# A change to a kernel

A Trainium2 kernel in raw Bass. Each change is traced through the code before it is run; then its result is given, and at the end why.

## The inputs

From the reference program:

~~~python
kernel_name = 'mk_vit_tower_cls_d1_tok_img768_r4_6a9a7d'
~~~

The reference program's inputs, by name, type and shape:

~~~text
x: float32 [32, 3, 84, 84]
cls_tok: float32 [1, 1, 192]
L0_tok_W: float32 [192, 3, 16, 16]
L0_tok_b: float32 [192]
L0_attn_W_attn: float32 [192, 576]
L0_attn_b_attn: float32 [576]
L0_attn_W_proj: float32 [192, 192]
L0_attn_b_proj: float32 [192]
L0_ffn_norm1_w: float32 [192]
L0_ffn_w_qkv: float32 [192, 1152]
L0_ffn_w_out: float32 [768, 192]
L0_ffn_norm2_w: float32 [192]
L0_ffn_w_router: float32 [192, 16]
L0_ffn_w_gate_up: float32 [16, 192, 768]
L0_ffn_w_down: float32 [16, 384, 192]
~~~

## The kernel

This version passes the check below. Parts that the changes do not touch are left out, as marked.

~~~python
from contextlib import ExitStack
import numpy as np
import concourse.bass as bass
from concourse import mybir
F32 = mybir.dt.float32
I32 = mybir.dt.int32
U32 = mybir.dt.uint32
ALU = mybir.AluOpType
ACT = mybir.ActivationFunctionType
AX = mybir.AxisListType
IMAGES, CH, SIDE, PATCH = 32, 3, 84, 16
GRID = SIDE // PATCH
S = GRID * GRID + 1
D = 192
C = 96
PK = CH * PATCH * PATCH // 128
IPT = 4
TILES = IMAGES // IPT
GT = 2
GROUPS = TILES // GT
GI = GT * IPT
CT = GI * S
H1, HD1 = 12, 16
HC = C // HD1
G, R, HD2 = 3, 4, 64
J = HD2 // 2
E, FF, TOPK = 16, 384, 2
TOKENS = IMAGES * S
SLOT_TILES = (TOPK * TOKENS + E * 127) // 128
PADS = (32 - S) * IPT * TILES
MOST = (TOKENS + 127) // 128
TABLE_TILES = E * MOST + 1 + (TOPK * PADS + 127) // 128
FEWEST = TOPK * TOKENS // 128
FIRST, AHEAD = 4, 8
STEPS = SLOT_TILES
LISTED = SLOT_TILES + 5
FLAT = TOKENS * D // 128
PIECES = 4
RT = TILES // 2
RANKS = 512 - 2 * RT * E
LATE_PARTS = 8
LN_EPS, RMS_EPS, MASKED = 1e-5, 1e-6, -1e30
PHASES, A_FIRST = 8, 3
LEAD = (("A", 0), ("B", 0), ("B", 1), ("B", 2))
FOLLOW = (("A", 1), ("A", 2), ("A", 3), ("B", 3))
_C = {}
_n = 0
for _name, _w in (("pos", D), ("who", 128), ("eye", 128), ("neghalf", 2 * GT), ("number", TILES), ("spare", TABLE_TILES),
                  ("mask1", S), ("mask2", S), ("head_of_row", HC),
                  ("group_of_row", G), ("turn", 4 * S), ("before", 128), ("ones", 128),
                  ("unrouted", 1), ("trash", TOPK * TILES), ("expert_slots", E), ("steps", MOST), ("less", E * E),
                  ("iota", E), ("tile_iota", LISTED)):
    _C[_name] = (_n, _w)
    _n += _w
NCONST = _n
NFIRST = _C["mask1"][0]
_F = {}
_n = 0
for _name, _w in (("bcls", D), ("wpatch", PK * D), ("wqkv1", 2 * 3 * D), ("wproj", 2 * D), ("small", 16),
                  ("bprow", D), ("wqk2", 2 * 5 * 2 * C), ("wv2", 2 * D), ("wout", 6 * D), ("wr", 2 * E),
                  ("w2row", D)):
    _F[_name] = (_n, _w)
    _n += _w
NFRONT = _n
GU0 = E * 3 * D
class Buffers:
    pass
def build_tower(nc, xp, fw, cst, wgu, wdn, moe_in, slots, resid, parts, out):
    ctx = ExitStack()
    with ctx:
        def sb(name, shape, dt=F32):
            return ctx.enter_context(nc.sbuf_tensor(name, shape, dt))
        def sem(name):
            return ctx.enter_context(nc.semaphore(name))
        big = sb("experts", [128, E * (3 * D + 4 * FF)])
        front = sb("front", [128, NFRONT])
        ct = sb("constants", [128, NCONST])
# ... lines 78 to 91 left out
        NR = 12 * GT
        mx = [sb("rowmax_a", [128, NR]), sb("rowmax_b", [128, NR])]
        sm = [sb("rowsum_a", [128, NR]), sb("rowsum_b", [128, NR])]
        rc = [sb("rowrecip_a", [128, NR]), sb("rowrecip_b", [128, NR])]
        ps = [ctx.enter_context(nc.psum_tensor(f"bank{i}", [128, 512], F32)) for i in range(8)]
        def const(name, rows=128):
            a, w = _C[name]
            return ct[0:rows, a:a + w]
        def fview(name, rows=128):
            a, w = _F[name]
            return front[0:rows, a:a + w]
        eye = const("eye")
# ... lines 104 to 116 left out
        at = [arena0]
        def carve(n, rows=128):
            a = at[0]
            at[0] += n
            assert at[0] <= arena_end
            return big[0:rows, a:a + n]
        def tokens(n=D):
            return carve(GT * n).rearrange("p (t n) -> p t n", t=GT)
        hand = [(tokens(), tokens(), tokens()) for _ in range(2)]
        def of_group(g, s):
            w = Buffers()
            w.s, w.ps = s, ps[4 * s:4 * s + 4]
            w.hB, w.zB, w.u = hand[g % 2]
            at[0] = (set0, set1)[s]
            return w
# ... lines 132 to 162 left out
        def patches(n):
            if n in (2, 3):
                return attended2[:, (n - 2) * PK * 128:(n - 1) * PK * 128]
            return xt[:, n % 2, :]
        set0 = set1 = at[0]
        A = [stage_a(g, 0, None) for g in range(1, GROUPS)]
        set1 = at[0]
        A = [stage_a(0, 1, by_key[:, :])] + A
        B = [stage_b(g, 1, probs2[:, :], by_key[:, :], attended2[:, :]) for g in range(GROUPS - 1)]
        B += [stage_b(3, 0, None, front[:, _F["wpatch"][0]:_F["small"][0]], xt_flat)]
        assert at[0] <= set1
        at = [0]
        def over(n, rows=128):
            a = at[0]
            at[0] += n
            assert at[0] <= NFRONT
            return front[0:rows, a:a + n]
        xy = over(STEPS * D)
        at = [0]
        def under(n, rows=128):
            a = at[0]
            at[0] += n
            assert at[0] <= G * GT * IPT * R * S
            return by_key[0:rows, a:a + n]
# ... lines 187 to 191 left out
        at = [0]
# ... lines 193 to 209 left out
        at = [0]
        def wide(n, rows=128):
            a = at[0]
            at[0] += n
            assert at[0] <= 2 * PK * 128
            return xt_flat[0:rows, a:a + n]
# ... lines 216 to 225 left out
        ei = sb("lists", [1, 3 * LISTED + 1], I32)
        first_in, consts_in, late_in, early_in = sem("first_in"), sem("consts_in"), sem("late_in"), sem("early_in")
        bias_in = sem("bias_in")
        patch_w_in, attn_w_in, rest_w_in = sem("patch_w_in"), sem("attn_w_in"), sem("rest_w_in")
        x_in = [sem(f"x_in{n}") for n in range(4)]
        pads_a = sem("pads_a")
        pads_set, fill_set, filled = sem("pads_set"), sem("fill_set"), sem("filled")
        base_done, base_ready, number_set = sem("base_done"), sem("base_ready"), sem("number_set")
        patch_done = sem("patch_done")
        h_ready, hb_ready = sem("h_ready"), sem("hb_ready")
        st_ready = [sem("st_ready_a"), sem("st_ready_b")]
        mom_ready = [sem("mom_ready_a"), sem("mom_ready_b")]
        ve_ready = [sem(f"ve_ready_{n}") for n in range(4)]
        rs_ready = [sem(f"rs_ready_{n}") for n in range(4)]
        z_ready = [sem("z_ready_a"), sem("z_ready_b")]
        zt_done, zt_ready = sem("zt_done"), sem("zt_ready")
        k_done, q_done, k_ready, q_ready = sem("k_done"), sem("q_done"), sem("k_ready"), sem("q_ready")
        v_done, v_a = sem("v_done"), sem("v_a")
        kbd_ready = sem("kbd_ready")
        s_done = [sem("s_done_a"), sem("s_done_b")]
        sm_ready = [sem("sm_ready_a"), sem("sm_ready_b")]
        max_ready = [sem("max_ready_a"), sem("max_ready_b")]
        sub_ready = [sem("sub_ready_a"), sem("sub_ready_b")]
        exp_ready = [sem("exp_ready_a"), sem("exp_ready_b")]
        sum_ready = [sem("sum_ready_a"), sem("sum_ready_b")]
        rc_ready = [sem("rc_ready_a"), sem("rc_ready_b")]
        pt_done, pt_ready = sem("pt_done"), sem("pt_ready")
        o_done, o_ready = sem("o_done"), sem("o_ready")
        ot_done, ot_ready = sem("ot_done"), sem("ot_ready")
        proj_done, h1_ready = sem("proj_done"), sem("h1_ready")
        sq_ready = sem("sq_ready")
        u_ready = [sem("u_ready_a"), sem("u_ready_b")]
        ut_done, ut_ready = sem("ut_done"), sem("ut_ready")
        v2_done, v2_ready = sem("v2_done"), sem("v2_ready")
        eo_done = sem("eo_done")
        rope_mul, rope_add = sem("rope_mul"), sem("rope_add")
        kbd2_ready = sem("kbd2_ready")
        p2_ready = sem("p2_ready")
        pt2_done, pbd_a, pbd_d = sem("pt2_done"), sem("pbd_a"), sem("pbd_d")
# ... lines 265 to 285 left out
        def tiles_used(eng):
            return eng.value_load(ei[0:1, 3 * LISTED:3 * LISTED + 1], min_val=1, max_val=SLOT_TILES)
        def load_late(eng, first, last):
            for n in range(first, last):
                if n < LATE_PARTS:
                    w = (E // 2) * 3 * D // LATE_PARTS
                    a = arena0 + n * w
                    eng.dma_start(big[:, a:a + w], wdn[:, a:a + w]).then_inc(late_in, 16)
                else:
                    w = (E // 2) * 4 * FF // (2 * LATE_PARTS)
                    a = (n - LATE_PARTS) * w
                    eng.dma_start(big[0:C, GU0 + a:GU0 + a + w], wgu[:, a:a + w]).then_inc(late_in, 16)
        def spread_values(copy, w, images, done):
            for i in images:
                for r in range(4):
                    last = copy(w.vbd[32 * r:32 * r + 32, :, i, :, r, :],
                                w.ps[0][32 * i:32 * i + 32, 0:GT * D]
                                .rearrange("p (t g r d) -> p t g r d", t=GT, g=G, r=4)[:, :, :, r, :])
            last.then_inc(done, 1)
        def stages(a_phases, b_phases, routing):
            phases = {"A": a_phases, "B": b_phases}
            for (stage, g), (other, other_g) in zip(LEAD, FOLLOW):
                for n in range(1, PHASES + 1):
                    turn = [(stage, g), (other, other_g)]
                    if stage == "B" and other == "A" and n == A_FIRST:
                        turn.reverse()
                    for what, group in turn:
                        phases[what][n - 1](group)
                        if (what, group) == LEAD[-1] and n in routing:
                            routing[n](0)
        def nothing(g):
            pass
        def piece(n):
            return slice(n * (FLAT // PIECES), (n + 1) * (FLAT // PIECES))
        def flat(rows):
            return rows.rearrange("a n -> (a n)").rearrange("(p m) -> p m", p=128)
        @block.sync
        def _(sp):
            def load_x(n):
                if n >= 4:
                    sp.wait_ge(patch_done, n - 1 if n >= 6 else n - 3)
                sp.dma_start(patches(n), xp[n]).then_inc(x_in[n % 4], 16)
            def load_front(name, last, done):
                a, b = _F[name][0], sum(_F[last])
                sp.dma_start(front[:, a:b], fw[:, a:b]).then_inc(done, 16)
# ... lines 331 to 339 left out
            def tokens_to_dram(g):
                sp.wait_ge(u_ready[1], g + 1)
                for i in range(IPT):
                    sp.dma_start(real_rows[i][:, g * GT:g * GT + GT, :],
                                 B[g].u[32 * i:32 * i + S, :, :]).then_inc(tokens_out[g % 2], 16)
# ... lines 345 to 394 left out
        def _(pool):
# ... lines 396 to 401 left out
            pool.wait_ge(fill_set, 2)
            pool.tensor_copy(empty[:, :, 1].bitcast(I32), const("spare")).then_inc(fill_set, 1)
            pool.iota(empty[:, :, 2].bitcast(I32), [[1, TABLE_TILES]], base=TOPK * TOKENS,
                      channel_multiplier=TABLE_TILES).then_inc(fill_set, 1)
            for k in range(TOPK):
                pool.tensor_copy(pay[:, k, :, 1].bitcast(I32), const("number")).then_inc(fill_set, 1)
                pool.tensor_scalar(pay[:, k, :, 2].bitcast(I32), const("number"), float(k * TOKENS), None, ALU.add)\
                    .then_inc(fill_set, 1)
            def pads(w):
                pool.memset(w.p2[:, :, :, :, S:32], 0.0)
                pool.memset(w.ot2a, 0.0)
                pool.memset(w.ot2b, 0.0)
                pool.memset(w.pbd, 0.0).then_inc(pads_set, 1)
            def rstd(g, n):
                s, cols = ((0, GT), (0, 2 * GT), None, (1, GT))[n]
                pool.wait_ge(ve_ready[n], g + 1)
                pool.tensor_tensor(rs[s][:, 0:cols], ve[s][:, 0:cols], const("neghalf")[:, 0:cols], ALU.pow)\
                    .then_inc(rs_ready[n], 1)
            def a1(g):
                w = A[g]
                rstd(g, 0)
            def a2(g):
                w = A[g]
                if g == 0:
                    pool.wait_ge(bias_in, 16)
                pool.wait_ge(z_ready[0], g + 1)
                pool.tensor_tensor(w.h, w.h, bprow.unsqueeze(1).to_broadcast([128, GT, D]), ALU.add).then_inc(hb_ready, 1)
            def a3(g):
                if g == 1:
                    pool.memset(B[0].p2[:, :, :, :, S:32], 0.0)
                    pool.wait_ge(patch_done, 4)
                    pool.memset(B[0].ot2a, 0.0)
                    pool.memset(B[0].ot2b, 0.0)
            def a6(g):
                if g == 0:
                    pool.wait_ge(o_done, 1)
                    pool.memset(B[0].pbd, 0.0).then_inc(pads_set, 1)
            def a8(g):
                w = A[g]
                rstd(g, 1)
            def b1(g):
                w = B[g]
                if B[g].s == 0:
                    pool.wait_ge(patch_done, TILES)
                    pool.wait_ge(proj_done, GROUPS)
                    pool.wait_ge(u_ready[0], GROUPS)
                    pads(B[g])
            def b2(g):
                w = B[g]
                for n in range(5):
                    pool.wait_ge(rope_mul, g * 5 + (n + 1))
                    to = w.kr if n == 0 else w.qr[:, :, :, n - 1, :]
                    pool.tensor_tensor(to, w.tmp[:, n % 2, :, 0], w.tmp[:, n % 2, :, 1], ALU.add).then_inc(rope_add, 1)
                    if n == 0:
                        pool.wait_ge(rope_add, g * 5 + 1)
# ... lines 457 to 462 left out
            def b6(g):
                w = B[g]
                rstd(g, 3)
                pool.wait_ge(x2_ready, g * 2 + 2)
                pool.tensor_tensor(hsum[:, bass.ds(g * GT, GT), :], w.hB, w.zB, ALU.add).then_inc(hsum_ready, 1)
            def scatter(q):
                pool.wait_ge(filled, 16)
                pool.wait_ge(fill_set, 4 + 2 * TOPK)
                pool.wait_ge(gates_set, TOPK * (q + 1))
                pool.wait_ge(idx_ready, q + 1)
                for t in range(RT * q, RT * q + RT):
                    for k in range(TOPK):
                        pool.indirect_dma_start(slots, bass.IndirectOffsetOnAxis(sidx[:, k, t:t + 1], 0),
                                                pay[:, k, t, :], None).then_inc(scattered, 16)
            stages([a1, a2, a3, nothing, nothing, a6, nothing, a8],
                   [b1, b2, nothing, nothing, nothing, b6, nothing, nothing], {7: scatter})
# ... lines 479 to 484 left out
            def gather(j):
                pool.wait_ge(entry_in[j], 16)
                pool.indirect_dma_start(xy[:, j * D:j * D + D], None, moe_in,
                                        bass.IndirectOffsetOnAxis(entry[:, j * 3 + 1:j * 3 + 2].bitcast(I32), 0)
                                        ).then_inc(gathered, 16)
            def scatter_y(j):
                pool.wait_ge(y_ready, j + 1)
                pool.indirect_dma_start(parts, bass.IndirectOffsetOnAxis(entry[:, j * 3 + 2:j * 3 + 3].bitcast(I32), 0),
                                        xy[:, j * D:j * D + D], None).then_inc(y_out, 16)
            def step(j):
                scatter_y(j)
                if j + AHEAD < STEPS:
                    if j < FEWEST:
                        pool.wait_ge(gathered, (j + AHEAD) * 16)
                        gather(j + AHEAD)
                    else:
                        with pool.If(used >= j + AHEAD):
                            pool.wait_ge(gathered, (j + AHEAD) * 16)
                            gather(j + AHEAD)
# ... lines 504 to 513 left out
        def _(act):
            act.dma_start(ct[:, 0:NFIRST], cst[:, 0:NFIRST]).then_inc(first_in, 16)
            act.dma_start(ct[:, NFIRST:], cst[:, NFIRST:]).then_inc(consts_in, 16)
            def a2(g):
                w = A[g]
                act.wait_ge(zt_done, g + 1)
                act.activation(w.fTa, w.ps[1][0:C, :], ACT.Copy).then_inc(zt_ready, 1)
# ... lines 521 to 535 left out
            def a4(g):
                w = A[g]
                act.wait_ge(sub_ready[0], g + 1)
                act.activation(w.s3, w.s3, ACT.Exp, scale=HD1 ** -0.5).then_inc(exp_ready[0], 1)
            def a5(g):
                w = A[g]
                act.wait_ge(pt_done, g * 2 + 1)
                act.activation(w.pT[:, 0:512], w.ps[3][:, :], ACT.Copy).then_inc(pt_ready, 1)
                act.wait_ge(pt_done, g * 2 + 2)
                act.activation(w.pT[:, 512:768], w.ps[0][:, 0:256], ACT.Copy).then_inc(pt_ready, 1)
            def a7(g):
                w = A[g]
                act.wait_ge(ot_done, g + 1)
                for c in range(2):
                    act.activation(w.fTa[:, 256 * c:256 * c + 256], w.ps[2][0:C, 256 * c:256 * c + 256], ACT.Identity,
                                   bias=small[:, 4 + c:5 + c]).then_inc(ot_ready, 1)
            def b1(g):
                w = B[g]
                act.wait_ge(ut_done, g + 1)
                for c in range(2):
                    act.activation(w.fTb[:, 256 * c:256 * c + 256], w.ps[0][0:C, 256 * c:256 * c + 256], ACT.Identity,
                                   scale=small[:, 6 + c:7 + c]).then_inc(ut_ready, 1)
            def b2(g):
                w = B[g]
                act.wait_ge(v2_done, g + 1)
                act.activation(w.v2.rearrange("p t n -> p (t n)"), w.ps[1][:, 0:GT * D], ACT.Copy).then_inc(v2_ready, 1)
            def b3(g):
                w = B[g]
                act.wait_ge(sub_ready[1], g + 1)
                act.activation(w.sc[0:104, :], w.sc[0:104, :], ACT.Exp, scale=HD2 ** -0.5).then_inc(exp_ready[1], 1)
            def b4(g):
                w = B[g]
                act.wait_ge(pads_set, 1 if B[g].s else 2)
                act.wait_ge(pt2_done, g * 2 + 1)
                for i in range(IPT):
                    rows = slice(32 * i, 32 * i + 32)
                    last = act.activation(w.pbd[rows, 0:2, :, i, :].rearrange("p g t n -> p (g t) n"),
                                          w.ps[2][rows, 0:4 * 104].rearrange("p (a n) -> p a n", a=4), ACT.Copy)
                last.then_inc(pbd_a, 1)
            def b5(g):
                w = B[g]
                act.wait_ge(pv2_done, g * 3 + 1)
                act.activation(w.ot2a[:, :, 0, :].rearrange("p r (i q) -> p r i q", i=IPT)[:, :, :, 0:S],
                               w.ps[0][:, 0:IPT * R * S].rearrange("p (i r q) -> p r i q", i=IPT, r=R),
                               ACT.Copy).then_inc(ot2_a, 1)
                act.wait_ge(pv2_done, g * 3 + 3)
                for t in range(GT):
                    last = act.activation(w.ot2b[:, :, t, :].rearrange("p r (i q) -> p r i q", i=IPT)[:, :, :, 0:S],
                                          w.ps[2][:, CT * t:CT * t + CT].rearrange("p (i r q) -> p r i q", i=IPT, r=2),
                                          ACT.Copy)
                last.then_inc(ot2_a, 1)
            def b6(g):
                w = B[g]
                for t in range(GT):
                    act.wait_ge(x2_ready, g * 2 + (t + 1))
                    act.activation(w.u[:, t, :], w.zB[:, t, :], ACT.Square,
                                   accum_out=ms[:, t:t + 1]).then_inc(sq_ready, 1)
            def b7(g):
                w = B[g]
                act.wait_ge(mt_done, g + 1)
                act.activation(w.fTb, w.ps[1][0:C, :], ACT.Copy).then_inc(mt_ready, 1)
            def gate_exp(q):
                act.wait_ge(gap_ready, q + 1)
                act.activation(eg[:, :], gap[:, :], ACT.Exp).then_inc(eg_ready, 1)
            def copy_ranks(q):
                act.wait_ge(ranks_done, q + 1)
                act.activation(ranks[:, :], ps[5][:, RANKS:], ACT.Copy).then_inc(ranks_read, 1)
# ... lines 603 to 613 left out
            def copy_x(j):
                act.wait_ge(xtr_done, j + 1)
                act.activation(xT, ps[6][0:C, 0:256], ACT.Copy).then_inc(xT_ready, 1)
            def silu(j):
                act.wait_ge(gate_done, j + 1)
                act.activation(sg, ps[0][:, 0:FF], ACT.Silu).then_inc(sg_ready, 1)
            def copy_h(j):
                act.wait_ge(htr_done, j + 1)
                act.activation(hT, ps[4][:, 0:FF], ACT.Copy).then_inc(hT_ready, 1)
            def step(j):
                copy_h(j - 1)
                silu(j)
                copy_x(j + 1)
# ... lines 627 to 644 left out
        def _(dve):
            def layer_stats(g, n, src, ready):
                for t in range(GT):
                    dve.wait_ge(ready, g + 1)
                    dve.bn_stats(st6[:, t, :], src[:, t, :]).then_inc(st_ready[n], 1)
                dve.wait_ge(st_ready[n], g * GT + GT)
                for t in range(GT):
                    last = dve.bn_aggr(mom[:, t, :], st6[:, t, :])
                last.then_inc(mom_ready[n], 1)
                dve.wait_ge(mom_ready[n], g + 1)
                last = dve.tensor_scalar(ve[0][:, 0:GT], mom[:, :, 1], LN_EPS, None, ALU.add)
                if n:
                    last = dve.tensor_scalar(ve[0][:, GT:2 * GT], mom[:, :, 1], 1.0 + RMS_EPS, RMS_EPS * LN_EPS,
                                             ALU.mult, ALU.add)
                last.then_inc(ve_ready[n], 1)
                dve.wait_ge(rs_ready[n], g + 1)
            def normalise(src, to, first, ready):
                for t in range(GT):
                    last = dve.tensor_scalar(to[:, t, :], src[:, t, :], mom[:, t, 0:1], rs[0][:, first + t:first + t + 1],
                                             ALU.subtract, ALU.mult)
                last.then_inc(ready, 1)
            def softmax(g, n, w, rows):
                mask = const("mask1" if n == 0 else "mask2", rows)
                s3 = w.s3
                for t in range(GT):
                    dve.wait_ge(s_done[n], g * GT + (t + 1))
                    bank = w.ps[(1 if n == 0 else 0) + t]
                    dve.tensor_tensor(s3[:, 12 * t:12 * t + 12, :],
                                      bank[0:rows, 0:12 * S].rearrange("p (h k) -> p h k", h=12),
                                      mask.unsqueeze(1).to_broadcast([rows, 12, S]), ALU.add).then_inc(sm_ready[n], 1)
                dve.wait_ge(sm_ready[n], g * GT + GT)
                dve.tensor_reduce(mx[w.s][0:rows, :], s3, AX.X, ALU.max).then_inc(max_ready[n], 1)
                dve.wait_ge(max_ready[n], g + 1)
                dve.tensor_tensor(s3, s3, mx[w.s][0:rows, :].unsqueeze(2).to_broadcast([rows, NR, S]),
                                  ALU.subtract).then_inc(sub_ready[n], 1)
                dve.wait_ge(exp_ready[n], g + 1)
                dve.tensor_reduce(sm[w.s][0:rows, :], s3, AX.X, ALU.add).then_inc(sum_ready[n], 1)
                dve.wait_ge(sum_ready[n], g + 1)
                dve.reciprocal(rc[w.s][0:rows, :], sm[w.s][0:rows, :]).then_inc(rc_ready[n], 1)
                dve.wait_ge(rc_ready[n], g + 1)
            dve.wait_ge(first_in, 16)
            dve.wait_ge(base_done, 1)
            dve.tensor_tensor(base[:, :], ps[0][:, 0:D], const("pos"), ALU.add).then_inc(base_ready, 1)
            dve.wait_ge(base_ready, 1)
            def a1(g):
                w = A[g]
                dve.wait_ge(patch_done, g * GT + GT)
                if g > 0:
                    dve.wait_ge(z_ready[0], g)
                if g >= 2:
                    dve.wait_ge(h1_ready, g)
                dve.tensor_tensor(w.h, w.ps[0][:, 0:GT * D].rearrange("p (t n) -> p t n", t=GT),
                                  base[:, :].unsqueeze(1).to_broadcast([128, GT, D]), ALU.add).then_inc(h_ready, 1)
                layer_stats(g, 0, w.h, h_ready)
                normalise(w.h, w.z, 0, z_ready[0])
            def a3(g):
                w = A[g]
                if g == 0:
                    dve.wait_ge(consts_in, 16)
                for c in range(2):
                    dve.wait_ge(k_ready, g * 2 + (c + 1))
                    last = dve.tensor_tensor(
                        w.kbd[:, c], w.k1[:, c].unsqueeze(2).to_broadcast([C, GI, HC, S]),
                        const("head_of_row", C).unsqueeze(1).unsqueeze(3).to_broadcast([C, GI, HC, S]), ALU.mult)
                last.then_inc(kbd_ready, 1)
            def a4(g):
                w = A[g]
                softmax(g, 0, w, 128)
            def a6(g):
                w = A[g]
                dve.wait_ge(o_done, g + 1)
                dve.tensor_tensor(w.o1.rearrange("p t (h d) -> p (t h) d", h=H1),
                                  w.ps[1][:, 0:GT * D].rearrange("p (h d) -> p h d", d=HD1),
                                  rc[w.s][:, :].unsqueeze(2).to_broadcast([128, NR, HD1]), ALU.mult).then_inc(o_ready, 1)
            def a8(g):
                w = A[g]
# ... lines 721 to 724 left out
                dve.tensor_tensor(w.hB, w.ps[3][:, 0:GT * D].rearrange("p (t n) -> p t n", t=GT), w.h,
                                  ALU.add).then_inc(h1_ready, 1)
                layer_stats(g, 1, w.hB, h1_ready)
                if g >= 2:
# ... lines 729 to 732 left out
            def b2(g):
                w = B[g]
                for n in range(5):
                    dve.wait_ge(eo_done, g * 5 + (n + 1))
                    if n >= 2:
                        dve.wait_ge(rope_add, g * 5 + (n - 1))
                    eo = w.ps[(2, 3, 0)[n % 3]][0:C, 0:2 * CT].rearrange("p (e i q) -> p e i q", e=2, i=GI)
                    turn = const("turn", C).rearrange("p (m e q) -> p m e q", m=2, e=2)
                    for m in range(2):
                        last = dve.tensor_tensor(w.tmp[:, n % 2, m], eo,
                                                 turn[:, m].unsqueeze(2).to_broadcast([C, 2, GI, S]), ALU.mult)
                    last.then_inc(rope_mul, 1)
            def b3(g):
                w = B[g]
                softmax(g, 1, w, 104)
                dve.wait_ge(pads_set, 1 if B[g].s else 2)
                for t in range(GT):
                    last = dve.tensor_tensor(
                        w.p2[:, t, :, :, 0:S],
                        w.sc[0:104, t * 12 * S:(t + 1) * 12 * S].rearrange("p (i g k) -> p g i k", i=IPT, g=G),
                        rc[w.s][0:104, 12 * t:12 * t + 12].rearrange("p (i g) -> p g i", i=IPT).unsqueeze(3)
                        .to_broadcast([104, G, IPT, S]), ALU.mult)
                last.then_inc(p2_ready, 1)
            def b4(g):
                w = B[g]
                dve.wait_ge(pt2_done, g * 2 + 2)
                for i in range(IPT):
                    rows = slice(32 * i, 32 * i + 32)
                    last = dve.tensor_copy(w.pbd[rows, 2, :, i, :], w.ps[3][rows, 0:2 * 104].rearrange("p (a n) -> p a n", a=2))
                last.then_inc(pbd_d, 1)
            def b5(g):
                w = B[g]
                dve.wait_ge(pv2_done, g * 3 + 2)
                dve.tensor_copy(w.ot2a[:, :, 1, :].rearrange("p r (i q) -> p r i q", i=IPT)[:, :, :, 0:S],
                                w.ps[1][:, 0:IPT * R * S].rearrange("p (i r q) -> p r i q", i=IPT, r=R)).then_inc(ot2_d, 1)
            def b6(g):
                w = B[g]
                for t in range(GT):
                    dve.wait_ge(wo_done, g * GT + (t + 1))
                    dve.tensor_tensor(w.zB[:, t, :], w.ps[(3, 0)[t]][:, 0:D], w.zB[:, t, :], ALU.add).then_inc(x2_ready, 1)
                dve.wait_ge(sq_ready, g * GT + GT)
                dve.tensor_scalar(ve[1][:, :], ms[:, :], 1.0 / D, RMS_EPS, ALU.mult, ALU.add).then_inc(ve_ready[3], 1)
                dve.wait_ge(rs_ready[3], g + 1)
                for t in range(GT):
                    last = dve.scalar_tensor_tensor(w.u[:, t, :], w.zB[:, t, :], rs[1][:, t:t + 1], w2row,
                                                    ALU.mult, ALU.mult)
                last.then_inc(u_ready[1], 1)
            def b8(g):
                w = B[g]
                dve.wait_ge(lg_done, g + 1)
                dve.tensor_copy(lg[:, bass.ds(g * (GT * E), GT * E)], w.ps[2][:, 0:GT * E]).then_inc(lg_ready, 1)
            done = [0]
            def then(ins):
                done[0] += 1
                ins.then_inc(r_dve, 1)
                dve.wait_ge(r_dve, done[0])
            def choose(q):
# ... lines 790 to 794 left out
                then(last)
                dve.tensor_tensor(gap[:, :], top[:, tiles, 1], top[:, tiles, 0], ALU.subtract).then_inc(gap_ready, 1)
                for t in ts:
                    last = dve.max_index(topi[:, t, :], top[:, t, :], lg[:, t * E:(t + 1) * E])
# ... lines 799 to 801 left out
                then(dve.tensor_tensor(oh[:, :, :, :].rearrange("p k t e -> p (k t) e"),
                                       const("iota").unsqueeze(1).to_broadcast([128, TOPK * RT, E]),
                                       topf[:, :, :].rearrange("p k t -> p (k t)").unsqueeze(2)
                                       .to_broadcast([128, TOPK * RT, E]), ALU.is_equal))
                dve.tensor_tensor(ohs[:, :, :], oh[:, 0], oh[:, 1], ALU.add).then_inc(ohs_ready, 1)
            def place(q):
                tiles = slice(RT * q, RT * q + RT)
# ... lines 809 to 825 left out
                dve.tensor_tensor(sidx[:, :, tiles], slot[:, :].rearrange("p (k t) -> p k t", k=TOPK),
                                  const("trash").rearrange("p (k t) -> p k t", k=TOPK)[:, :, tiles],
                                  ALU.add).then_inc(idx_ready, 1)
            stages([a1, nothing, a3, a4, nothing, a6, nothing, a8], [nothing, b2, b3, b4, b5, b6, nothing, b8],
                   {1: choose, 5: place})
# ... lines 831 to 855 left out
            def gated(j):
                dve.wait_ge(up_done, j + 1)
                dve.wait_ge(sg_ready, j + 1)
                dve.tensor_tensor(hh, ps[2][:, 0:FF], sg, ALU.mult).then_inc(hh_ready, 1)
            def scaled_y(j):
                dve.wait_ge(y_done, j + 1)
                dve.tensor_scalar(xy[:, bass.ds(j * D, D)], ps[5][:, 0:D], entry[:, bass.ds(j * 3, 1)], None,
                                  ALU.mult).then_inc(y_ready, 1)
# ... lines 864 to 874 left out
            for n in range(PIECES):
                cols = piece(n)
                dve.wait_ge(piece_in[n], 32)
                dve.tensor_tensor(halves[1][:, cols], halves[1][:, cols], flat_h[:, cols], ALU.add).then_inc(piece_sum, 1)
                dve.wait_ge(piece_sum, n + 1)
                dve.tensor_tensor(halves[0][:, cols], halves[0][:, cols], halves[1][:, cols], ALU.add).then_inc(piece_ready, 1)
        @block.tensor
        def _(pe):
            mm = pe.matmul
            def turned(bank, src):
                for t in range(GT):
                    for c in range(2):
                        last = pe.transpose(bank[0:C, 256 * c + 128 * t:256 * c + 128 * t + 128],
                                            src[:, t, C * c:C * c + C], eye)
                return last
            def real(fT, c):
                return fT[:, 256 * c:256 * c + 256].rearrange("p (i q) -> p i q", q=32)[:, :, 0:S]
            def keep_busy(bank, count):
                for _ in range(count):
                    mm(bank[:, 0:96], eye, eye[:, 0:96], start=True, stop=True)
            def a1(g):
                w = A[g]
                if g >= 2:
                    pe.wait_ge(pt_ready, g * 2)
                for t in range(GT):
                    n = g * GT + t
                    pe.wait_ge(x_in[n % 4], (n // 4 + 1) * 16)
                    for k in range(PK):
                        last = mm(w.ps[0][:, D * t:D * t + D], patches(n)[:, 128 * k:128 * k + 128], wpatch[:, k, :],
                                  start=(k == 0), stop=(k == PK - 1))
                    last.then_inc(patch_done, 1)
            def a2(g):
                w = A[g]
                if g == 0:
                    keep_busy(w.ps[3], 13)
                pe.wait_ge(z_ready[0], g + 1)
                turned(w.ps[1], w.z).then_inc(zt_done, 1)
            def a3(g):
# ... lines 913 to 915 left out
                pe.wait_ge(zt_ready, g + 1)
                for c in range(2):
                    for k in range(2):
                        last = mm(w.ps[2][0:C, CT * c:CT * c + CT], wqkv1[:, k, D + C * c:D + C * c + C], real(w.fTa, k),
                                  start=(k == 0), stop=(k == 1))
                last.then_inc(k_done, 1)
                for t in range(GT):
                    for k in range(2):
                        last = mm(w.ps[0][:, D * t:D * t + D], w.fTa[:, 256 * k + 128 * t:256 * k + 128 * t + 128],
                                  wqkv1[:, k, 2 * D:3 * D], start=(k == 0), stop=(k == 1))
                last.then_inc(v_done, 1)
                if g >= 2:
                    pe.wait_ge(h1_ready, g)
                for c in range(2):
                    for k in range(2):
                        last = mm(w.ps[3][0:C, 256 * c:256 * c + 256], wqkv1[:, k, C * c:C * c + C],
                                  w.fTa[:, 256 * k:256 * k + 256], start=(k == 0), stop=(k == 1))
                last.then_inc(q_done, 1)
            def a4(g):
                w = A[g]
                pe.wait_ge(q_ready, g * 2 + 2)
                if g == 0:
                    keep_busy(w.ps[1], 9)
                pe.wait_ge(kbd_ready, g + 1)
                for t in range(GT):
                    for i in range(IPT):
                        for c in range(2):
                            last = mm(w.ps[1 + t][32 * i:32 * i + 32, HC * S * c:HC * S * (c + 1)],
                                      w.q1[:, c, 128 * t + 32 * i:128 * t + 32 * i + 32],
                                      w.kbd[:, c, IPT * t + i].rearrange("p h k -> p (h k)"), start=True, stop=True,
                                      tile_position=(0, 32 * i))
                    last.then_inc(s_done[0], 1)
            def a5(g):
                w = A[g]
                keep_busy(w.ps[3], (4, 12, 0, 0)[g])
                pe.wait_ge(exp_ready[0], g + 1)
                pe.wait_ge(v_a, g + 1)
                for n in range(G):
                    for t in range(GT):
                        a = (12 * t + 4 * n) * 32
                        last = pe.transpose(w.ps[(3, 3, 0)[n]][:, 256 * (n % 2) + 128 * t:256 * (n % 2) + 128 * t + 128],
                                            w.scp[:, a:a + 128], eye)
                    if n:
                        last.then_inc(pt_done, 1)
            def a6(g):
                w = A[g]
                pe.wait_ge(pt_ready, g * 2 + 2)
                for t in range(GT):
                    for i in range(IPT):
                        for n in range(G):
                            a = 256 * n + 128 * t + 32 * i
                            last = mm(w.ps[1][32 * i:32 * i + 32, D * t + 64 * n:D * t + 64 * n + 64], w.pT[:, a:a + 32],
                                      w.vbd[:, t, i, n].rearrange("p r d -> p (r d)"), start=True, stop=True,
                                      tile_position=(0, 32 * i))
                last.then_inc(o_done, 1)
            def a7(g):
                w = A[g]
                pe.wait_ge(o_ready, g + 1)
                turned(w.ps[2], w.o1).then_inc(ot_done, 1)
            def a8(g):
                w = A[g]
                pe.wait_ge(ot_ready, g * 2 + 2)
                for t in range(GT):
                    for k in range(2):
                        last = mm(w.ps[3][:, D * t:D * t + D], w.fTa[:, 256 * k + 128 * t:256 * k + 128 * t + 128],
                                  wproj[:, k, :], start=(k == 0), stop=(k == 1))
                last.then_inc(proj_done, 1)
            def b1(g):
                w = B[g]
                keep_busy(w.ps[0], (9, 0, 10, 0)[g])
                pe.wait_ge(u_ready[0], g + 1)
                turned(w.ps[0], w.u).then_inc(ut_done, 1)
            def b2(g):
# ... lines 989 to 991 left out
                for t in range(GT):
                    for k in range(2):
                        last = mm(w.ps[1][:, D * t:D * t + D], w.fTb[:, 256 * k + 128 * t:256 * k + 128 * t + 128],
                                  wv2[:, k, :], start=(k == 0), stop=(k == 1))
                last.then_inc(v2_done, 1)
                if g in (1, 2):
                    pe.wait_ge(lg_ready, g)
                for n in range(5):
                    if n >= 3:
                        pe.wait_ge(rope_mul, g * 5 + (n - 2))
                    for e in range(2):
                        for k in range(2):
                            last = mm(w.ps[(2, 3, 0)[n % 3]][0:C, CT * e:CT * e + CT], wqk2[:, k, (n + 4) % 5, e, :],
                                      real(w.fTb, k), start=(k == 0), stop=(k == 1))
                    last.then_inc(eo_done, 1)
            def b3(g):
                w = B[g]
                pe.wait_ge(rope_add, g * 5 + 5)
                pe.wait_ge(kbd2_ready, g + 1)
                pe.wait_ge(v2_ready, g + 1)
                if g == 2:
                    pe.wait_ge(ranks_read, 1)
                for t in range(GT):
                    for i in range(IPT):
                        for e in range(2):
                            last = mm(w.ps[t][0:104, G * S * i:G * S * (i + 1)],
                                      w.qr[:, e, IPT * t + i].rearrange("p r q -> p (r q)"),
                                      w.kbd2[:, e, IPT * t + i].rearrange("p g k -> p (g k)"),
                                      start=(e == 0), stop=(e == 1))
                    last.then_inc(s_done[1], 1)
            def b4(g):
                w = B[g]
                keep_busy(w.ps[3], (20, 20, 4, 17)[g])
                pe.wait_ge(p2_ready, g + 1)
                for n in range(G):
                    for t in range(GT):
                        a = (n % 2) * GT * 104 + 104 * t
                        last = pe.transpose(w.ps[(2, 2, 3)[n]][:, a:a + 104], w.p2[:, t, n].rearrange("p i k -> p (i k)"),
                                            eye[0:104, 0:104])
                    if n:
                        last.then_inc(pt2_done, 1)
            def b5(g):
                w = B[g]
                pe.wait_ge(pbd_a, g + 1)
                pe.wait_ge(pbd_d, g + 1)
                for t in range(GT):
                    for n in range(2):
                        last = mm(w.ps[t][64 * n:64 * n + 64, 0:IPT * R * S], w.v2[:, t, 64 * n:64 * n + 64],
                                  w.pbd[:, n, t].rearrange("p i n -> p (i n)"), start=True, stop=True,
                                  tile_position=(0, 64 * n))
                    last.then_inc(pv2_done, 1)
                for t in range(GT):
# ... lines 1044 to 1048 left out
            def b6(g):
                w = B[g]
                pe.wait_ge(ot2_a, g * 2 + 2)
                pe.wait_ge(ot2_d, g + 1)
                for t in range(GT):
                    for k in range(6):
                        last = mm(w.ps[(3, 0)[t]][:, 0:D], w.ot2a[:, k, t, :] if k < R else w.ot2b[:, k - R, t, :],
                                  wout[:, k, :], start=(k == 0), stop=(k == 5))
                    last.then_inc(wo_done, 1)
            def b7(g):
                w = B[g]
                keep_busy(w.ps[1], (7, 7, 0, 11)[g])
                pe.wait_ge(u_ready[1], g + 1)
                turned(w.ps[1], w.u).then_inc(mt_done, 1)
            def b8(g):
                w = B[g]
                pe.wait_ge(mt_ready, g + 1)
                for t in range(GT):
                    for k in range(2):
                        last = mm(w.ps[2][:, E * t:E * t + E], w.fTb[:, 256 * k + 128 * t:256 * k + 128 * t + 128],
                                  wr[:, k, :], start=(k == 0), stop=(k == 1))
                last.then_inc(lg_done, 1)
            pe.wait_ge(first_in, 16)
            pe.wait_ge(patch_w_in, 16)
            mm(ps[0][:, 0:D], const("who", 2), bcls, start=True, stop=True).then_inc(base_done, 1)
            pe.wait_ge(base_ready, 1)
            def ranks(q):
                if q:
                    keep_busy(ps[5], 8)
                pe.wait_ge(ohs_ready, q + 1)
                if q == 0:
                    pe.wait_ge(v2_ready, 3)
                flat = ohs[:, :, :].rearrange("p t e -> p (t e)")
                mm(ps[5][:, RANKS:RANKS + RT * E], const("before"), flat, start=True, stop=True)
                mm(ps[5][:, RANKS + RT * E:RANKS + 2 * RT * E], const("ones"), flat,
                   start=True, stop=True).then_inc(ranks_done, 1)
            stages([a1, a2, a3, a4, a5, a6, a7, a8], [b1, b2, b3, b4, b5, b6, b7, b8], {2: ranks})
            ranks(1)
            def x_turn(j):
                pe.wait_ge(gathered, j * 16 + 16)
                for c in range(2):
                    last = pe.transpose(ps[6][0:C, 128 * c:128 * c + 128], xy[:, j * D + C * c:j * D + C * c + C], eye)
                last.then_inc(xtr_done, 1)
            def gate_or_up(e, half, done):
                for k in range(2):
                    last = mm(ps[2 * half][:, 0:FF], xT[:, 128 * k:128 * k + 128],
                              big[0:C, bass.ds(e * (4 * FF) + (GU0 + 2 * FF * k + FF * half), FF)],
                              start=(k == 0), stop=(k == 1))
                last.then_inc(done, 1)
            def h_turn(j):
                pe.wait_ge(hh_ready, j + 1)
                for k in range(3):
                    last = pe.transpose(ps[4][:, 128 * k:128 * k + 128], hh[:, 128 * k:128 * k + 128], eye)
                last.then_inc(htr_done, 1)
            def down(j, first=False):
                e = pe.value_load(ei[0:1, bass.ds(j, 1)], min_val=0, max_val=E - 1)
                pe.wait_ge(hT_ready, j + 1)
                if not first:
                    pe.wait_ge(y_ready, j)
                for k in range(3):
                    last = mm(ps[5][:, 0:D], hT[:, 128 * k:128 * k + 128],
                              big[:, bass.ds(e * (3 * D) + D * k, D)], start=(k == 0), stop=(k == 2))
                last.then_inc(y_done, 1)
            def step(j, prior=True, first=False):
                e = pe.value_load(ei[0:1, bass.ds(j + LISTED, 1)], min_val=0, max_val=E - 1)
                with pe.If(e < E // 2):
                    pe.wait_ge(late_in, 16 * 3 * LATE_PARTS)
                if prior:
                    h_turn(j - 1)
                pe.wait_ge(xT_ready, j + 1)
                gate_or_up(e, 0, gate_done)
                gate_or_up(e, 1, up_done)
                x_turn(min(j + 1, STEPS - 1))
                if prior:
                    down(j - 1, first)
# ... lines 1124 to 1141 left out
def table_of_constants():
    t = np.zeros((128, NCONST), np.float32)
    def put(name, a):
        a = np.asarray(a, np.float32)
        at, w = _C[name]
        t[:a.shape[0], at:at + w] = a.reshape(a.shape[0], w)
    row = np.arange(128)
    q = row % 32
    j = np.arange(D)
    i = np.arange(S - 1, dtype=np.float32)[:, None]
    angle = i / np.power(np.float32(10000.0), ((2 * (j // 2)).astype(np.float32) / np.float32(D)))
    pos = np.sin(angle + np.where(j % 2 == 1, np.float32(np.pi / 2), np.float32(0.0)).astype(np.float32))
    full = np.zeros((128, D), np.float32)
    for b in range(IPT):
        full[32 * b + 1:32 * b + S] = pos
    put("pos", full)
    key = np.arange(S)[None, :]
    put("mask1", np.where(key <= q[:, None], 0.0, MASKED))
    put("mask2", np.where(key <= (row[:104] % S)[:, None], 0.0, MASKED))
    put("head_of_row", row[:C, None] // HD1 == np.arange(HC))
    put("group_of_row", row[:C, None] // J == np.arange(G))
    inv = (1.0 / np.power(np.float32(10000.0), np.arange(0, HD2, 2, dtype=np.float32) / np.float32(HD2))).astype(np.float32)
    f = np.arange(S, dtype=np.float32)[None, :] * inv[row[:C] % J][:, None]
    put("turn", np.stack([np.cos(f), -np.sin(f), np.sin(f), np.cos(f)], 1))
    put("eye", np.eye(128))
    put("before", row[:, None] < row[None, :])
    put("ones", np.ones((128, 128)))
    put("unrouted", (99.0 * (q >= S))[:, None])
    trash = np.zeros((128, TOPK, TILES))
    pads = np.flatnonzero(q >= S)
    trash[pads] = (E * MOST + 1) * 128 + np.arange(TOPK * PADS).reshape(len(pads), TOPK, TILES)
    put("trash", trash)
    put("expert_slots", np.broadcast_to(MOST * 128 * np.arange(E), (128, E)))
    put("steps", np.broadcast_to(128.0 * np.arange(MOST), (128, MOST)))
    less = (np.arange(E)[None, :] < np.arange(E)[:, None]).reshape(1, -1)
    put("less", np.broadcast_to(less, (128, E * E)))
    put("iota", np.broadcast_to(np.arange(E), (128, E)))
    put("tile_iota", np.broadcast_to(np.arange(LISTED), (128, LISTED)))
    put("neghalf", np.full((128, 2 * GT), -0.5))
    put("who", np.stack([(q >= 1) & (q < S), q == 0]))
# ... lines 1182 to 1184 left out
def kernel(x, cls_tok, L0_tok_W, L0_tok_b, L0_attn_W_attn, L0_attn_b_attn, L0_attn_W_proj, L0_attn_b_proj,
# ... lines 1186 to 1196 left out
    def put(name, a):
        at, w = _F[name]
        fw[:a.shape[0], at:at + w] = a.reshape(a.shape[0], w)
    def chunks(a, n):
        return a.reshape(n, a.shape[0] // n, -1).transpose(1, 0, 2)
# ... lines 1202 to 1215 left out
    at = _F["small"][0]
    fw[:C, at:at + 8] = cols
    at = _F["bcls"][0]
# ... lines 1219 to 1226 left out
    args = [nc.dram_tensor(n, a.shape, F32, kind="ExternalInput").ap() for n, a in arrays.items()]
    moe_in = nc.dram_tensor("moe_in", (TOKENS + 128, D), F32, kind="Internal").ap()
    slots = nc.dram_tensor("slots", (TABLE_TILES * 128, 3), F32, kind="Internal").ap()
    resid = nc.dram_tensor("resid", (TOKENS, D), F32, kind="Internal").ap()
    parts = nc.dram_tensor("parts", (TOPK * TOKENS + TABLE_TILES * 128, D), F32, kind="Internal").ap()
    out = nc.dram_tensor("out", (TOKENS, D), F32, kind="ExternalOutput").ap()
# ... lines 1233 to 1236 left out
~~~

## The check

Each version is built for the chip and then run in the instruction-level simulator with its race detector on. The run must end, and the outputs must be finite and agree with the reference within bounds. A version can fail by a data race, a semaphore race, a deadlock, NaN or inf, wrong values, a read of memory that it has not written, or a refusal by the build. The simulator fills memory that was never written with NaN and refuses most reads of bytes that still belong to an earlier tile.

## Change 1, to the kernel above

~~~diff
--- before.py
+++ after.py
@@ -46,7 +46,7 @@
 _C = {}
 _n = 0
 for _name, _w in (("pos", D), ("who", 128), ("eye", 128), ("neghalf", 2 * GT), ("number", TILES), ("spare", TABLE_TILES),
-                  ("mask1", S), ("mask2", S), ("head_of_row", HC),
+                  ("mask1", S), ("same_query", 104), ("head_of_row", HC),
                   ("group_of_row", G), ("turn", 4 * S), ("before", 128), ("ones", 128),
                   ("unrouted", 1), ("trash", TOPK * TILES), ("expert_slots", E), ("steps", MOST), ("less", E * E),
                   ("iota", E), ("tile_iota", LISTED)):
@@ -243,7 +243,6 @@
         v_done, v_a = sem("v_done"), sem("v_a")
         kbd_ready = sem("kbd_ready")
         s_done = [sem("s_done_a"), sem("s_done_b")]
-        sm_ready = [sem("sm_ready_a"), sem("sm_ready_b")]
         max_ready = [sem("max_ready_a"), sem("max_ready_b")]
         sub_ready = [sem("sub_ready_a"), sem("sub_ready_b")]
         exp_ready = [sem("exp_ready_a"), sem("exp_ready_b")]
@@ -664,19 +663,19 @@
                                              ALU.subtract, ALU.mult)
                 last.then_inc(ready, 1)
             def softmax(g, n, w, rows):
-                mask = const("mask1" if n == 0 else "mask2", rows)
                 s3 = w.s3
+                banks = [w.ps[(1 if n == 0 else 0) + t][0:rows, 0:12 * S].rearrange("p (h k) -> p h k", h=12)
+                         for t in range(GT)]
                 for t in range(GT):
                     dve.wait_ge(s_done[n], g * GT + (t + 1))
-                    bank = w.ps[(1 if n == 0 else 0) + t]
-                    dve.tensor_tensor(s3[:, 12 * t:12 * t + 12, :],
-                                      bank[0:rows, 0:12 * S].rearrange("p (h k) -> p h k", h=12),
-                                      mask.unsqueeze(1).to_broadcast([rows, 12, S]), ALU.add).then_inc(sm_ready[n], 1)
-                dve.wait_ge(sm_ready[n], g * GT + GT)
-                dve.tensor_reduce(mx[w.s][0:rows, :], s3, AX.X, ALU.max).then_inc(max_ready[n], 1)
-                dve.wait_ge(max_ready[n], g + 1)
-                dve.tensor_tensor(s3, s3, mx[w.s][0:rows, :].unsqueeze(2).to_broadcast([rows, NR, S]),
-                                  ALU.subtract).then_inc(sub_ready[n], 1)
+                    dve.tensor_reduce(mx[w.s][0:rows, 12 * t:12 * t + 12], banks[t], AX.X, ALU.max)\
+                       .then_inc(max_ready[n], 1)
+                for t in range(GT):
+                    dve.wait_ge(max_ready[n], g * GT + (t + 1))
+                    last = dve.tensor_tensor(s3[:, 12 * t:12 * t + 12, :], banks[t],
+                                             mx[w.s][0:rows, 12 * t:12 * t + 12].unsqueeze(2).to_broadcast([rows, 12, S]),
+                                             ALU.subtract)
+                last.then_inc(sub_ready[n], 1)
                 dve.wait_ge(exp_ready[n], g + 1)
                 dve.tensor_reduce(sm[w.s][0:rows, :], s3, AX.X, ALU.add).then_inc(sum_ready[n], 1)
                 dve.wait_ge(sum_ready[n], g + 1)
@@ -931,18 +930,26 @@
                         last = mm(w.ps[3][0:C, 256 * c:256 * c + 256], wqkv1[:, k, C * c:C * c + C],
                                   w.fTa[:, 256 * k:256 * k + 256], start=(k == 0), stop=(k == 1))
                 last.then_inc(q_done, 1)
+            def mask_keys(bank, rows, queries, at):
+                mm(bank[rows, 0:12 * S].rearrange("p (h k) -> p h k", h=12), queries,
+                   const("mask1", queries.shape[0]).unsqueeze(1).to_broadcast([queries.shape[0], 12, S]),
+                   start=True, stop=False, tile_position=at)
             def a4(g):
                 w = A[g]
                 pe.wait_ge(q_ready, g * 2 + 2)
                 if g == 0:
-                    keep_busy(w.ps[1], 9)
+                    pe.wait_ge(consts_in, 16)
+                    keep_busy(w.ps[1], 5)
+                for t in range(GT):
+                    for i in range(IPT):
+                        mask_keys(w.ps[1 + t], slice(32 * i, 32 * i + 32), eye[0:32, 0:32], (0, 32 * i))
                 pe.wait_ge(kbd_ready, g + 1)
                 for t in range(GT):
                     for i in range(IPT):
                         for c in range(2):
                             last = mm(w.ps[1 + t][32 * i:32 * i + 32, HC * S * c:HC * S * (c + 1)],
                                       w.q1[:, c, 128 * t + 32 * i:128 * t + 32 * i + 32],
-                                      w.kbd[:, c, IPT * t + i].rearrange("p h k -> p (h k)"), start=True, stop=True,
+                                      w.kbd[:, c, IPT * t + i].rearrange("p h k -> p (h k)"), start=False, stop=(c == 1),
                                       tile_position=(0, 32 * i))
                     last.then_inc(s_done[0], 1)
             def a5(g):
@@ -1012,12 +1019,14 @@
                 if g == 2:
                     pe.wait_ge(ranks_read, 1)
                 for t in range(GT):
+                    mask_keys(w.ps[t], slice(0, 104), const("same_query", S), None)
+                for t in range(GT):
                     for i in range(IPT):
                         for e in range(2):
                             last = mm(w.ps[t][0:104, G * S * i:G * S * (i + 1)],
                                       w.qr[:, e, IPT * t + i].rearrange("p r q -> p (r q)"),
                                       w.kbd2[:, e, IPT * t + i].rearrange("p g k -> p (g k)"),
-                                      start=(e == 0), stop=(e == 1))
+                                      start=False, stop=(i == IPT - 1 and e == 1))
                     last.then_inc(s_done[1], 1)
             def b4(g):
                 w = B[g]
@@ -1157,7 +1166,7 @@
     put("pos", full)
     key = np.arange(S)[None, :]
     put("mask1", np.where(key <= q[:, None], 0.0, MASKED))
-    put("mask2", np.where(key <= (row[:104] % S)[:, None], 0.0, MASKED))
+    put("same_query", np.arange(S)[:, None] == (row[:104] % S)[None, :])
     put("head_of_row", row[:C, None] // HD1 == np.arange(HC))
     put("group_of_row", row[:C, None] // J == np.arange(G))
     inv = (1.0 / np.power(np.float32(10000.0), np.arange(0, HD2, 2, dtype=np.float32) / np.float32(HD2))).astype(np.float32)
~~~

### Trace

1. The diff, hunk by hunk.
- Constants: `mask2` (S = 26 columns) becomes `same_query` (104 columns), at the same place in `_C` after `mask1`. `NCONST` grows by 78.
- Semaphores: `sm_ready` goes.
- DVE `softmax`: the mask add goes. Two `tensor_reduce` calls now read the score banks into halves of `mx`, then two subtracts read the banks and write `s3`. `max_ready` counts 2 per group.
- PE `mask_keys` is new. `a4` writes the mask into `w.ps[1]`, `w.ps[2]` before `kbd_ready`, and its score matmuls become `start=False`. `a4` at g = 0 waits on `consts_in`, and `keep_busy` drops to 5.
- PE `b3`: the mask goes into `w.ps[0]`, `w.ps[1]`, and scores use `start=False`.
- Host table: `same_query` is filled instead of `mask2`.

2. Constants. Columns before `mask1`: 192 + 128 + 128 + 4 + 8 + 116 = 576 = `NFIRST`. `mask1` and `same_query` therefore both lie in `ct[:, NFIRST:]`, which the second ACT DMA brings in with `consts_in`. The growth is 78 * 4 = 312 bytes per partition. That is small, and the complete total cannot be formed because some allocations are left out. `put("same_query", ...)` has shape (26, 104), and `t[:26, at:at+104]` takes it. The printed `softmax` was the only printed user of `mask2`.

3. Does PE see the constants before reading them? The first `mask_keys` is in `a4(0)`, since the first pair is A0 and A1 and `turn` has A0 first. `pe.wait_ge(consts_in, 16)` stands before it and covers everything later on PE, `b3` included. `eye` was covered by `first_in`. One DMA gives 16, so the wait is satisfiable and only the whole transfer meets it.

4. Mask value in A. `queries = eye[0:32, 0:32]` (K = 32, M = 32), moving operand `mask1` rows 0..31 as [32, 12, 26], output [32, 12, 26] at partitions 32i. Output row q is mask row q, because row % 32 = q. Row 0 is 0 at key 0 and -1e30 elsewhere; row 25 is all 0; pad rows 26..31 are all 0. The old mask at partition 32i + q was the same row. Products 0 * -1e30 are zero, so no NaN arises. Output width is 312 fp32 = 1248 bytes, within one bank.

5. Mask value in B. The stationary operand [26, 104] has a one at (q, p) where p % 26 = q. Output row p is `mask1[p % 26]`, with key <= p % 26 allowed. For p = 0 that is row 0, for p = 27 row 1, for p = 103 row 25 (103 = 3 * 26 + 25). This equals old `mask2`. Columns are 12 blocks of 26, and the scores use 78 columns per image i, 4 * 78 = 312, also blocks of 26 keys. The layouts agree.

6. Written bits in A. `mask_keys(... (0, 32 * i))` with `start=True` clears the bank in quadrant i only and sets columns 0..311 there. The Trainium skill's PSUM page gives the cleared region as bank × written quadrants, and says a later matmul without the flag adds where bits are set. For t = 0: masks i = 0..3 hit quadrants 0..3 in turn, none clearing another. Then scores c = 0 (columns 0..155) and c = 1 (156..311) add onto the mask. Does anything with `start=True` hit these banks between? `keep_busy(w.ps[1], 5)` is before the masks, and the next PE instruction after the masks is the wait on `kbd_ready`. Nothing intervenes. The stops fall at c = 1, the last matmul in each quadrant; the stop flag has no effect on data.

7. Written bits in B. The mask for t has M = 104, four quadrants, columns 0..311. The old code started at each (i, e = 0); now all 8 matmuls per t add. Within each column range e = 0 and e = 1 are summed as before. `ps[5]` also carries ranks in columns 384..511 (`RANKS = 512 - 128`). `ranks(0)` uses `start=True` in `ps[5]`, which is `w.ps[1]` of set 1, and would clear the mask's bits if it fell inside. It is issued after `b2(2)` and before `b3(2)`, and `ranks(1)` after all stages. Conversely, the mask clears only bits, not rank data, and `pe.wait_ge(ranks_read, 1)` for g = 2 stands before the masks. That closes.

8. The moved write in A: does the mask overwrite data still being read? `w.ps[1]` held the z transposes, read by ACT into `fTa` with `zt_ready`; PE waited `zt_ready >= g + 1` in `a3`. `w.ps[2]` held K. The old `kbd_ready` wait implied both `k_ready` increments; the masks now rely on `q_ready >= 2g + 2`. DVE's A functions are printed with no increment of `k_ready` or `q_ready`, and GpSimd cannot read PSUM, so both come from ACT's left-out part between `a2` and `a4`. PE finishes K before Q (`k_done`, `v_done`, `q_done`). The skill's TensorE page calls ACT strict FIFO. If the second Q copy follows the K copies, the wait covers the reads. The order itself is in unseen lines, and nothing printed contradicts it.

9. The same place against the other group. A0 uses banks 4..7 and A1 banks 0..3; B0/A2, B1/A3 and B2/B3 likewise split the sets. No other reader touches the banks being masked.

10. Moved write in B: the masks come after `rope_add >= 5g + 5`, `kbd2_ready` and `v2_ready`. Bank 0's last content was `eo` for n = 2, read by DVE before its `rope_mul`, and bank 1's was V, read by ACT before `v2_ready`. All are ordered.

11. DVE counts. g = 0: the reduces make `max_ready` 1, 2, and the waits are for 1 and 2. g = 1: 3, 4. g = 3: 7, 8, waits g * 2 + (t + 1) = 7, 8. Each subtract waits for its own half of `mx`, so the same-engine read-after-write is fenced. The only printed incrementer per n is this function, on one queue. `sub_ready` is still once per group, on the second subtract; DVE is in order, so `exp` sees both halves.

12. DVE bank conflicts. While DVE reduces bank t = 0, PE may write bank t = 1, a different bank. DVE now reads both banks until the subtracts end, longer than before. PE's next writers there are `a5` and `a6` in A, behind `exp_ready`, and `b5` in B, behind `p2_ready` through `pbd_a`/`pbd_d`. `a5` writes banks 3 and 0, and `keep_busy(w.ps[3])` uses bank 3. `b4` writes 2 and 3. No clash. `mx` reuse follows waits on `exp_ready` and `rc_ready`.

13. Removed waits: `sm_ready` ordered the first write of `s3` before the max. `s3` is now first written by the subtract, so that dependency is gone. Its earlier readers are fenced by the unchanged `s_done` path.

14. Operands. Each subtract has one PSUM and one SBUF tensor. The new matmuls are fp32 SBUF in, fp32 PSUM out. K = 32 with position (0, 32i) starts at row 0, as the operands do. K = 26 with `None` is like the call for `who` with K = 2. Both mask and score matmuls use row position 0, so they are not disjoint row tiles racing on a bank. The zero-step broadcast is only a moving read. The Trainium skill does not forbid it; its dim 0 is a real row step.

15. Weighing. No certain fault appears. The masked keys keep about -1e30, the maximum is always a permitted key, and the exponentials match the old ones. The riskiest new access is the early mask write to `w.ps[2]` in `a4`. `pe.wait_ge(q_ready, g * 2 + 2)` closes it, given K copies before the last Q copy on ACT. Remaining doubt lies in that unseen order and in builder acceptance of the mask matmul. The forecast is a pass.

Verdict before the run: it passes the check (chance of passing: 85 in 100).

### Result

The version passed the check. It also gave the right result on a Trainium2 chip.

## Why change 1 passed

A near version failed with a data race:

~~~text
RaceCondition: Single-core race (core 0)
READ(constants) without proper synchronization with prior op WRITE(constants) that updates consts_in to 16, but this READ only waited on consts_in >= 0. The prior op is SDMA packets on HWDGE queue of Activation (qActDynamicHW) engines 0,1,2,3,4,5,6,7,8,9,10,11,12,13,14,15 (#1 on engine 0).
Prior Instruction I-1134 : ACT DMACopy out=[dt.float32@constants_set+576:[[1420, 128], [1, 844]]] in=[dt.float32@cst_set+576:[[1420, 128], [1, 844]]] queue=qActDynamicHW mode=Copy oob_is_err=True cce_op=AluOpType.bypass single_packet=False ant_dge_precooked=True  update:S[consts_in]+=16
[cut]
~~~

From that version to this one:

~~~diff
--- before.py
+++ after.py
@@ -938,9 +938,10 @@
                 w = A[g]
                 pe.wait_ge(q_ready, g * 2 + 2)
+                if g == 0:
+                    pe.wait_ge(consts_in, 16)
+                    keep_busy(w.ps[1], 5)
                 for t in range(GT):
                     for i in range(IPT):
                         mask_keys(w.ps[1 + t], slice(32 * i, 32 * i + 32), eye[0:32, 0:32], (0, 32 * i))
-                if g == 0:
-                    keep_busy(w.ps[1], 9)
                 pe.wait_ge(kbd_ready, g + 1)
                 for t in range(GT):
@@ -949,5 +950,5 @@
                             last = mm(w.ps[1 + t][32 * i:32 * i + 32, HC * S * c:HC * S * (c + 1)],
                                       w.q1[:, c, 128 * t + 32 * i:128 * t + 32 * i + 32],
-                                      w.kbd[:, c, IPT * t + i].rearrange("p h k -> p (h k)"), start=False, stop=True,
+                                      w.kbd[:, c, IPT * t + i].rearrange("p h k -> p (h k)"), start=False, stop=(c == 1),
                                       tile_position=(0, 32 * i))
                     last.then_inc(s_done[0], 1)
@@ -1026,5 +1027,5 @@
                                       w.qr[:, e, IPT * t + i].rearrange("p r q -> p (r q)"),
                                       w.kbd2[:, e, IPT * t + i].rearrange("p g k -> p (g k)"),
-                                      start=False, stop=(e == 1))
+                                      start=False, stop=(i == IPT - 1 and e == 1))
                     last.then_inc(s_done[1], 1)
             def b4(g):
~~~

The riskiest point is that PE itself now reads `mask1`, which lies in the half of the constants that the second ACT DMA loads. Before the change DVE read the mask, behind its own `dve.wait_ge(consts_in, 16)` in `a3`, and PE's score matmuls stood behind `kbd_ready`. The masks are now issued above that wait, so `pe.wait_ge(consts_in, 16)` in `a4` at g == 0 keeps them right.

The near version issued the masks without it. Its message names the DMA write of columns 576 onwards (844 of 1420) and a read that "only waited on consts_in >= 0". The reader is likely the `const("mask1", ...)` operand of `mask_keys`. The rule, from the message and code, is that the consuming engine needs an ordering on the load's full 16.

The same hunk puts `keep_busy(w.ps[1], 5)` ahead of the masks. In the near version it followed them. By the PSUM skill page its `start=True` would clear the bank's written bits in all four quadrants, so scores in columns 96..311 would overwrite the mask of t = 0, and columns 0..95 would already hold part of `eye`. That second fault was not run; the race came first. By the same page the stop flags have no effect on data.

The trace in hindsight. The forecast was right. Step 3 decided it, with step 6 closing the `keep_busy` order.

Step 9 is false in "No other reader touches the banks being masked": `copy_ranks` reads `ps[5]`, which is `w.ps[1]` of set 1; `ranks_read` guards it, as step 7 said. Step 10 is false for g = 2 in "bank 1's was V": `ranks(0)` writes columns 384..511 there after V. Step 12 is false in "PE's next writers there are `a5` and `a6` in A": `a5` writes banks 3 and 0, as the same step says, and the next writers of the masked banks 1 and 2 are `a6` and `a7`. Both still stand behind `exp_ready`, so its conclusion holds.

The sums 576, 78 * 4 = 312 bytes, 384 and the `max_ready` counts hold on recounting; the message confirms 576.

Step 8 rested on left-out ACT lines for the K and Q copies. The pass settles that order for the simulator and shows that the build accepts the mask matmul; the chip run gave the right result.

To carry over. When a mask moves from one engine's add into an accumulating matmul issued above an old wait, check that the new engine itself is ordered behind the constant's load, and that no `start=True` filler matmul falls between the seed and the scores in that bank.
